# A change to a kernel

A Trainium2 kernel in Tile for eight cores. Each change is traced through the code before it is run; then its result is given, and at the end why.

## The inputs

From the reference program:

~~~python
kernel_name = 'mk_recurrent_d1_jaxref_r4_ec451e'
_drawn_inputs = setup_float32
def setup_float32(seed: int=0):
    np.random.seed(seed)
    _w = jnp.asarray
    def _L0_attn_setup():
        import jax, jax.numpy as jnp
        import numpy as np
        B, S, D = (4, 512, 256)
        key = jax.random.key(0)
        kx, kq, kk, kv = jax.random.split(key, 4)
        bound = float(np.sqrt(6.0 / (D + D)))
        return {'x': jax.random.normal(kx, (B, S, D), dtype=jnp.float32), 'WQ': jax.random.uniform(kq, (D, D), jnp.float32, -bound, bound), 'WK': jax.random.uniform(kk, (D, D), jnp.float32, -bound, bound), 'WV': jax.random.uniform(kv, (D, D), jnp.float32, -bound, bound)}
    _L0_attn_in = _L0_attn_setup()
    def _L0_ffn_setup():
        import jax, jax.numpy as jnp
        import numpy as np
        E = 8
        G = 4
        LG = 2
        TOPK = 2
        ROUTE_SCALE = 1.0
        def _grouped_mm(x, w, counts):
            counts = counts.astype(jnp.int32)
            if hasattr(jax.lax, 'ragged_dot'):
                return jax.lax.ragged_dot(x, w, counts)
            offs = jnp.cumsum(counts)
            eid = jnp.searchsorted(offs, jnp.arange(x.shape[0]), side='right')
            oh = jax.nn.one_hot(eid, w.shape[0], dtype=x.dtype)
            return jnp.einsum('nd,ne,edh->nh', x, oh, w)
        key = jax.random.key(0)
        ks = jax.random.split(key, 8)
        bs, slen, dim, hid, shid = (2, 512, 256, 128, 256)
        std = 0.02
        return {'x': jax.random.normal(ks[0], (bs, slen, dim), jnp.float32), 'w_gate': jax.random.normal(ks[1], (E, dim), jnp.float32) * std, 'w1': jax.random.normal(ks[2], (E, dim, hid), jnp.float32) * std, 'w2': jax.random.normal(ks[3], (E, hid, dim), jnp.float32) * std, 'w3': jax.random.normal(ks[4], (E, dim, hid), jnp.float32) * std, 'sw1': jax.random.normal(ks[5], (shid, dim), jnp.float32) * std, 'sw2': jax.random.normal(ks[6], (dim, shid), jnp.float32) * std, 'sw3': jax.random.normal(ks[7], (shid, dim), jnp.float32) * std, 'expert_bias': jnp.zeros((E,), jnp.float32)}
    _L0_ffn_in = _L0_ffn_setup()
    _d = {'L0_attn_x': _L0_attn_in['x'], 'L0_attn_WQ': _L0_attn_in['WQ'], 'L0_attn_WK': _L0_attn_in['WK'], 'L0_attn_WV': _L0_attn_in['WV'], 'L0_ffn_w_gate': _L0_ffn_in['w_gate'], 'L0_ffn_w1': _L0_ffn_in['w1'], 'L0_ffn_w2': _L0_ffn_in['w2'], 'L0_ffn_w3': _L0_ffn_in['w3'], 'L0_ffn_sw1': _L0_ffn_in['sw1'], 'L0_ffn_sw2': _L0_ffn_in['sw2'], 'L0_ffn_sw3': _L0_ffn_in['sw3'], 'L0_ffn_expert_bias': _L0_ffn_in['expert_bias']}
    _x0 = _d['L0_attn_x']
    _d['L0_attn_x'] = jax.random.normal(jax.random.fold_in(jax.random.key(0), 1), (8, 512, 256), dtype=_x0.dtype)
    del _x0
    return _d
def setup_float32(seed=0):
    import zlib
    import numpy as np
    out = dict(_drawn_inputs(seed))
    spreads = {'L0_ffn_expert_bias': (0.0, 0.8)}
    factors = {'L0_attn_WQ': 8.0,
     'L0_attn_WK': 8.0,
     'L0_attn_WV': 8.0,
     'L0_ffn_w_gate': 8.0,
     'L0_ffn_w1': 8.0,
     'L0_ffn_w2': 8.0,
     'L0_ffn_w3': 8.0,
     'L0_ffn_sw1': 8.0,
     'L0_ffn_sw2': 8.0,
     'L0_ffn_sw3': 8.0}
    for name, (base, spread) in spreads.items():
        noise = np.random.default_rng([zlib.crc32(name.encode()), seed]).standard_normal(out[name].shape)
        drawn = base * np.exp(spread * noise) if base else spread * noise
        out[name] = jnp.asarray(drawn.astype(out[name].dtype))
    for name, factor in factors.items():
        out[name] = (out[name] * factor).astype(out[name].dtype)
    return out
def setup_inputs():
    return {k: jnp.asarray(v).astype(jnp.bfloat16) for k, v in setup_float32(0).items()}
~~~

## The kernel

This version passes the check below.

~~~python
from contextlib import ExitStack
from concourse import bass, mybir
from concourse.libnrt import (
    PhysicalAddress,
    get_dma_mask_from_physical,
    logical_to_physical_core_id,
)
from concourse.masks import make_causal_mask, make_identity
BF = mybir.dt.bfloat16
F32 = mybir.dt.float32
AF = mybir.ActivationFunctionType
OP = mybir.AluOpType
AX = mybir.AxisListType
ET = mybir.EngineType
GROUPS = [list(range(8))]
BIG = 1e30
PADV = -3e38
def input_shard_spec():
    every = ("core_a", "core_b", "hbm")
    return {
        "L0_attn_x": (every, None, None),
        "L0_ffn_sw1": (every, None),
        "L0_ffn_sw2": (every, None),
        "L0_ffn_sw3": (every, None),
        "L0_ffn_w1": (every, None, None),
        "L0_ffn_w3": (every, None, None),
    }
def view(ap, off, dims):
    return bass.AP(ap.tensor, ap.offset + off, [list(ap.ap[0])] + [list(d) for d in dims])
def kernel(tc, ins, outs):
    nc = tc.nc
    x = ins["L0_attn_x"]
    out = outs[0]
    dma, act, dve, pe, pool = nc.sync, nc.scalar, nc.vector, nc.tensor, nc.gpsimd
    with ExitStack() as es:
        sb = es.enter_context(tc.sbuf_pool(name="sb", bufs=1))
        mm = es.enter_context(tc.psum_pool(name="mm", bufs=8))
        es.enter_context(tc.manual_schedule(engines={ET.PE, ET.Activation, ET.DVE, ET.Pool}))
        def T(name, shape, dt=BF):
            return sb.tile(shape, dt, name=name)
        def pmm():
            return mm.tile([128, 512], F32, name="mm_t")
        def ptp():
            return pmm()[:].bitcast(BF)[:, 0:512]
        xt = [T(f"xt{i}", [128, 2, 256]) for i in range(2)]
        xr = x[0].rearrange("(h t p) d -> h p t d", h=2, p=128)
        WQ, WK, WV = (T(n, [128, 2, 256]) for n in ("WQ", "WK", "WV"))
        sw = T("sw", [96, 256])
        w13 = T("w13", [128, 2, 2, 128])
        w2 = T("w2", [128, 8, 256])
        wg = T("wg", [8, 256])
        bias = T("bias", [128, 8])
        def wload(eng, t, key):
            eng.dma_start(out=t[:], in_=ins[key].rearrange("(k p) n -> p k n", p=128))
        dma.dma_start(out=xt[0][:], in_=xr[0])
        pool.dma_start(out=wg[:], in_=ins["L0_ffn_w_gate"][:, :])
        act.dma_start(out=xt[1][:], in_=xr[1])
        wload(dma, WQ, "L0_attn_WQ")
        wload(dma, WK, "L0_attn_WK")
        for i, key in enumerate(("L0_ffn_sw1", "L0_ffn_sw3", "L0_ffn_sw2")):
            dma.dma_start(out=sw[32 * i:32 * i + 32, :], in_=ins[key][:, :])
        wload(dma, WV, "L0_attn_WV")
        for i, key in enumerate(("L0_ffn_w1", "L0_ffn_w3")):
            dma.dma_start(out=w13[:, :, i, :], in_=ins[key][0].rearrange("(p k) h -> p k h", k=2))
        act.preload_act_table_set("natural_log_exp_and_others")
        def expert_loads():
            dve.memset(w2[0:1, 0, 0:1], 0.0)
            dma.dma_start(out=w2[:], in_=ins["L0_ffn_w2"].rearrange("g h d -> h g d"))
        def xtile(t):
            return xt[t // 2][:, t % 2, :]
        ones = T("ones", [128, 512])
        dve.memset(ones[:], 1.0)
        ident = T("ident", [128, 128])
        make_identity(nc, ident[:])
        eps = T("eps", [128, 1], F32)
        pool.memset(eps[:], 1e-5)
        pool.dma_start(out=bias[:], in_=ins["L0_ffn_expert_bias"][:].partition_broadcast(128))
        warm = pmm()
        def spin(n, cols=512):
            for _ in range(n):
                pe.matmul(warm[:, 0:cols], lhsT=ones[:, 0:128], rhs=ones[:, 0:cols], start=True, stop=True)
        spin(5)
        gp = T("gp", [128, 4, 22], F32)
        dve.memset(gp[:], PADV)
        Lg = T("Lg", [128, 4, 4, 7])
        dve.memset(Lg[:], -1.5)
        eidx = T("eidx", [128, 8], F32)
        geb = T("geb", [128, 8, 9])
        dve.memset(geb[:], 1.0)
        sel8 = T("sel8", [64, 8])
        zero64 = T("zero64", [64, 8], F32)
        dve.memset(zero64[:], 0.0)
        Z = T("Z", [128, 2, 120])
        dve.memset(Z[:], 0.0)
        with nc.allow_low_precision("0/1 selection"):
            dve.tensor_reduce(out=sel8[:], in_=ident[0:64, 0:64].rearrange("p (r e) -> p e r", e=8), axis=AX.X, op=OP.add)
        TRI = T("TRI", [64, 8], F32)
        dve.tensor_tensor_scan(out=TRI[:], data0=sel8[:], data1=zero64[:], initial=0.0, op0=OP.add, op1=OP.add)
        a8 = T("a8", [8, 8, 256])
        recv = T("recv", [64, 1], F32)
        swall = T("swall", [128, 8, 192])
        AB = T("AB", [64, 256])
        Rall = T("Rall", [128, 9, 16])
        pool.memset(Rall[:], 0.0)
        ev = [T(f"ev{q}", [128, 8, 256]) for q in range(4)]
        cc = es.enter_context(
            tc.collective(replica_groups=GROUPS, shared_outs=[a8[:], recv[:], Rall[:], swall[:], AB[:]] + [e[:] for e in ev], sems=11)
        )
        pos = T("pos", [128, 8], F32)
        soff = T("soff", [8, 8], F32)
        cmask = T("cmask", [128, 128])
        bcon = T("bcon", [128, 3, 4], F32)
        def pool_constants():
            pool.iota(eidx[:], pattern=[[1, 8]], base=0, channel_multiplier=0, allow_small_or_imprecise_dtypes=True)
            pool.iota(pos[:], pattern=[[256, 4], [1, 2]], base=0, channel_multiplier=2, allow_small_or_imprecise_dtypes=True)
            pool.iota(soff[:], pattern=[[-128, 8]], base=0, channel_multiplier=0, allow_small_or_imprecise_dtypes=True)
            pool.affine_select(out=soff[:], in_=soff[:], compare_op=OP.is_equal, fill=0.0, base=0, pattern=[[0, 8]],
                               channel_multiplier=1)
            make_causal_mask(nc, cmask[:], mask_val=-BIG)
            pool.tensor_copy(bcon[:, 1:3, :], view(bias[:], 0, [[1, 2], [2, 4]]))
            pool.tensor_tensor(out=bcon[:, 0, :], in0=bcon[:, 1, :], in1=bcon[:, 2, :], op=OP.add)
        def k2(ap):
            return ap.rearrange("p (k s) -> p k s", k=2)
        def bc8(ap4):
            return ap4.unsqueeze(2).to_broadcast([128, 4, 8])
        ps = {}
        def copy(eng, d, src):
            (eng.copy if eng is act else eng.tensor_copy)(d, src)
        def evict_half(d, key, m, eng):
            copy(eng, d[:, m, :], k2(ps[key])[:, m, :])
        def evict(d, key, eng):
            copy(eng, d[:], k2(ps[key]))
        st = T("st", [128, 4, 6], F32)
        mv = T("mv", [128, 4, 2], F32)
        vep = T("vep", [128, 4], F32)
        rstd = T("rstd", [128, 4], F32)
        xn = [T(f"xn{t}", [128, 256]) for t in range(4)]
        sq = T("sq", [128, 256])
        def stats(tiles):
            for t in tiles:
                dve.bn_stats(out=st[:, t, :], in_=xtile(t))
            for t in tiles:
                dve.bn_aggr(out=mv[:, t, :], in_=st[:, t, :])
        def stats_act(t, step):
            if step == 0:
                act.activation(out=sq[:], in_=xtile(t), func=AF.Copy, scale=1.0 / 256, accum_out=mv[:, t, 0:1])
            if step == 1:
                act.activation(out=sq[:], in_=xtile(t), func=AF.Square, scale=-1.0, bias=mv[:, t, 0:1], accum_out=mv[:, t, 1:2])
        def inv_std(h):
            s = slice(2 * h, 2 * h + 2)
            if h == 1:
                act.activation(out=vep[:, 2:3], in_=mv[:, 2, 1:2], func=AF.Ln, bias=eps[:])
                act.activation(out=vep[:, 3:4], in_=mv[:, 3, 1:2], func=AF.Ln, bias=eps[:], scale=1.0 / 256)
            else:
                act.activation(out=vep[:, s], in_=mv[:, s, 1], func=AF.Ln, bias=eps[:])
            act.activation(out=rstd[:, s], in_=vep[:, s], func=AF.Exp, scale=-0.5)
        def norm(t, eng):
            eng.tensor_scalar(out=xn[t][:], in0=xtile(t), scalar1=mv[:, t, 0:1], scalar2=rstd[:, t:t + 1],
                              op0=OP.subtract, op1=OP.mult)
        xnT = [T(f"xnT{h}", [128, 2, 256]) for h in range(2)]
        WT = [T(f"WT{i}", [128, 2, 256]) for i in range(2)]
        swm = T("swm", [128, 192])
        wgs = T("wgs", [128, 2, 8])
        def trans4(key, src):
            p = ps[key] = ptp()
            for a in range(2):
                for k in range(2):
                    o = k * 256 + a * 128
                    pe.transpose(p[:, o:o + 128], src[a][:, k * 128:(k + 1) * 128], ident[:])
        def xntrans(h):
            trans4(f"xnT{h}", [xn[2 * h][:], xn[2 * h + 1][:]])
        def swtrans():
            p = ps["sw"] = ptp()
            for k in range(2):
                pe.transpose(p[:, k * 96:(k + 1) * 96], sw[:, k * 128:(k + 1) * 128], ident[0:96, 0:96])
        def send_shared():
            inc = cc.remote_dma_broadcast_einops(swall[:], swm[:], remote_sem=cc.sems[7], repeat="R p f -> S p R f")
            cc.wait_inc(cc.sems[7], inc, acquire=[swall[:]])
        def wtrans(key, w):
            trans4(key, [w[:, 0, :], w[:, 1, :]])
        def wgtrans():
            p = ps["wg"] = ptp()
            for k in range(2):
                pe.transpose(p[:, k * 8:k * 8 + 8], wg[:, k * 128:(k + 1) * 128], ident[0:8, 0:8])
        def gate_weights():
            dve.tensor_copy(wgs[:], ps["wg"][:, 0:16].rearrange("p (k e) -> p k e", k=2))
        def logits(h):
            if "lg" not in ps:
                ps["lg"] = pmm()[:, 0:32]
            for t in range(2):
                o = (2 * h + t) * 8
                for k in range(2):
                    pe.matmul(ps["lg"][:, o:o + 8], lhsT=xnT[h][:, k, t * 128:(t + 1) * 128], rhs=wgs[:, k, :],
                              start=(k == 0), stop=(k == 1))
        M = T("M", [128, 2, 256])
        def qkmat():
            p = ps["M"] = pmm()
            for a in range(2):
                for n in range(2):
                    pe.matmul(p[:, a * 256:(a + 1) * 256], lhsT=WT[0][:, n, a * 128:(a + 1) * 128], rhs=WT[1][:, n, :],
                              start=(n == 0), stop=(n == 1))
        TT = [T(f"TT{h}", [128, 2, 256]) for h in range(2)]
        V = [T(f"V{h}", [128, 2, 256]) for h in range(2)]
        hT = [T(f"hT{t}", [128, 2, 128]) for t in range(4)]
        s1 = [T(f"s1{t}", [128, 2, 128]) for t in range(4)]
        def proj(key, W, h):
            p = ps[key] = pmm()[:]
            for m in range(2):
                for k in range(2):
                    pe.matmul(p[:, m * 256:(m + 1) * 256], lhsT=W(k, m), rhs=xnT[h][:, k, :],
                              start=(k == 0), stop=(k == 1))
        def queries(h):
            proj(f"TT{h}", lambda k, m: M[:, k, m * 128:(m + 1) * 128], h)
        def hidden(h, i):
            proj(f"p{i}{h}", lambda k, m: view(swall[:], 768 * m + 2 * i + k, [[6, 128]]), h)
        def values(h):
            p = ps[f"V{h}"] = pmm()[:]
            for t in range(2):
                for k in range(2):
                    pe.matmul(p[:, t * 256:(t + 1) * 256], lhsT=xnT[h][:, k, t * 128:(t + 1) * 128], rhs=WV[:, k, :],
                              start=(k == 0), stop=(k == 1))
        def part(key, t):
            return k2(ps[f"{key}{t // 2}"])[:, :, (t % 2) * 128:(t % 2 + 1) * 128]
        def hidden_silu(t):
            act.activation(out=s1[t][:], in_=part("p0", t), func=AF.Silu)
        def hidden_mult(t):
            dve.tensor_tensor(out=hT[t][:], in0=s1[t][:], in1=part("p1", t), op=OP.mult)
        P = [T(f"P{t}", [128, 512]) for t in range(4)]
        PT = [T(f"PT{t}", [128, 512]) for t in range(4)]
        nmx = T("nmx", [128, 4], F32)
        rsum = T("rsum", [128, 4], F32)
        def scores(t):
            p = ps[f"s{t}"] = pmm()
            h = t // 2
            for j in range(h + 1):
                n = 256 if j < h else (t % 2 + 1) * 128
                for m in range(2):
                    pe.matmul(p[:, j * 256:j * 256 + n], lhsT=TT[h][:, m, (t % 2) * 128:(t % 2 + 1) * 128],
                              rhs=xnT[j][:, m, 0:n], start=(m == 0), stop=(m == 1 and j < h))
            pe.matmul(p[:, t * 128:(t + 1) * 128], lhsT=ident[:], rhs=cmask[:], start=False, stop=True)
        def smax(t):
            dve.tensor_reduce(out=nmx[:, t:t + 1], in_=ps[f"s{t}"][:, 0:(t + 1) * 128], axis=AX.X, op=OP.max, negate=True)
        def sexp(t):
            n = (t + 1) * 128
            act.activation(out=P[t][:, 0:n], in_=ps[f"s{t}"][:, 0:n], func=AF.Exp, bias=nmx[:, t:t + 1],
                           accum_out=rsum[:, t:t + 1])
        def ptrans(t):
            p = ps[f"pt{t}"] = ptp()
            for j in range(t + 1):
                pe.transpose(p[:, j * 128:(j + 1) * 128], P[t][:, j * 128:(j + 1) * 128], ident[:])
        def ptcopy(t, eng):
            n = (t + 1) * 128
            (eng.copy if eng is act else eng.tensor_copy)(PT[t][:, 0:n], ps[f"pt{t}"][:, 0:n])
        mx = T("mx", [128, 4], F32)
        d2 = T("d2", [128, 4, 8], F32)
        exx = T("exx", [128, 4, 3, 4], F32)
        smx = T("smx", [128, 4], F32)
        rcs = T("rcs", [128, 4], F32)
        bs = T("bs", [128, 4, 12], F32)
        sc = T("sc", [128, 4, 8], F32)
        rg = T("rg", [128, 4, 4], F32)
        mp = T("mp", [128, 4, 8], F32)
        m8 = T("m8", [128, 4, 8], F32)
        i8 = T("i8", [128, 4, 8], mybir.dt.uint16)
        E = T("E", [128, 4, 2, 8])
        gpa = gp[:]
        def gate(step, eng=dve):
            if step == "mx":
                eng.tensor_reduce(out=mx[:], in_=ps["lg"].rearrange("p (t e) -> p t e", t=4), axis=AX.X, op=OP.max)
            if step == "d2":
                eng.tensor_tensor(out=d2[:], in0=ps["lg"].rearrange("p (t e) -> p t e", t=4), in1=bc8(mx[:]), op=OP.subtract)
            if step == "ex":
                act.activation(out=view(exx[:], 4, [[12, 4], [1, 4], [4, 2]]), in_=view(d2[:], 0, [[8, 4], [2, 4], [1, 2]]),
                               func=AF.Exp)
            if step == "gpe":
                eng.tensor_tensor(out=exx[:, :, 0, :], in0=exx[:, :, 1, :], in1=exx[:, :, 2, :], op=OP.add)
            if step == "sum":
                eng.tensor_reduce(out=smx[:], in_=exx[:, :, 1:3, :], axis=AX.XY, op=OP.add)
            if step == "bs":
                eng.tensor_tensor(out=bs[:], in0=view(bcon[:], 0, [[0, 4], [1, 12]]), in1=smx[:].unsqueeze(2).to_broadcast([128, 4, 12]),
                                  op=OP.mult)
            if step == "ss":
                eng.tensor_tensor(out=view(gp[:], 3, [[22, 4], [7, 3], [1, 4]]), in0=exx[:],
                                  in1=bs[:].rearrange("p t (b g) -> p t b g", b=3), op=OP.add)
            if step == "rc":
                eng.reciprocal(rcs[:], smx[:])
            if step == "sc":
                eng.tensor_tensor(out=view(sc[:], 0, [[8, 4], [1, 2], [2, 4]]), in0=exx[:, :, 1:3, :],
                                  in1=view(rcs[:], 0, [[1, 4], [0, 2], [0, 4]]), op=OP.mult)
            if step == "Lg":
                eng.tensor_tensor(out=Lg[:, :, :, 0:3], in0=view(gpa, 0, [[22, 4], [1, 4], [1, 3]]),
                                  in1=view(gpa, 3, [[22, 4], [1, 4], [0, 3]]), op=OP.is_ge)
                eng.tensor_tensor(out=Lg[:, :, :, 3:6], in0=view(gpa, 4, [[22, 4], [1, 4], [1, 3]]),
                                  in1=view(gpa, 3, [[22, 4], [1, 4], [0, 3]]), op=OP.is_gt)
            if step == "rg":
                eng.tensor_reduce(out=rg[:], in_=Lg[:], axis=AX.X, op=OP.add)
            if step == "mp":
                for e in range(2):
                    dve.scalar_tensor_tensor(out=view(mp[:], e, [[8, 4], [2, 4]]), in0=rg[:], scalar=-BIG,
                                             in1=view(gpa, 10 + 7 * e, [[22, 4], [1, 4]]), op0=OP.mult, op1=OP.min)
            if step == "top":
                for t in range(4):
                    dve.max(out=m8[:, t, :], in_=mp[:, t, :])
            if step == "ix":
                for t in range(4):
                    dve.max_index(out=i8[:, t, :], in_max=m8[:, t, :], in_values=mp[:, t, :])
            if step == "E":
                dve.tensor_tensor(out=E[:], in0=view(i8[:], 0, [[8, 4], [1, 2], [0, 8]]),
                                  in1=view(eidx[:], 0, [[0, 4], [0, 2], [1, 8]]), op=OP.is_equal)
        csend = T("csend", [8, 8], F32)
        def send_rows():
            inc = cc.remote_dma_broadcast_einops(a8[:], xn[0][0:8, :], remote_sem=cc.sems[0], repeat="R p f -> S p R f")
            cc.wait_inc(cc.sems[0], inc, acquire=[a8[:]])
        def counts():
            ps["cnt"] = pmm()[0:8, 0:1]
            for j in range(8):
                pe.matmul(ps["cnt"], lhsT=E[:, j // 2, j % 2, :], rhs=ones[:, 0:1], start=(j == 0), stop=(j == 7))
        def place_counts():
            dve.tensor_tensor(out=csend[:], in0=soff[:], in1=ps["cnt"].to_broadcast([8, 8]), op=OP.add)
        def send_counts():
            inc = cc.remote_dma_broadcast_einops(recv[:], csend[:].unsqueeze(2), remote_sem=cc.sems[1],
                                                 rearrange="R p S f -> S (R p) f")
            cc.wait_inc(cc.sems[1], inc, acquire=[recv[:]])
        x8 = T("x8", [128, 2, 8])
        ABm = T("ABm", [8, 256])
        B = T("B", [128, 64])
        EW = T("EW", [128, 4, 2, 8])
        G = T("G", [128, 8, 8])
        OHW = [T(f"OHW{h}", [128, 4, 64]) for h in range(2)]
        OT = [T(f"OT{h}", [64, 512]) for h in range(2)]
        S = [T(f"S{h}", [128, 4, 128]) for h in range(2)]
        H = T("H", [128, 64])
        def rows8():
            ps["x8"] = ptp()
            for k in range(2):
                pe.transpose(ps["x8"][:, k * 8:k * 8 + 8], a8[:, 0, k::2], ident[0:8, 0:8])
        def rows8_copy():
            dve.tensor_copy(x8[:], ps["x8"][:, 0:16].rearrange("p (k e) -> p k e", k=2))
        def first():
            p = ps["AB"] = pmm()[0:8, 0:256]
            for k in range(2):
                pe.matmul(p, lhsT=x8[:, k, :], rhs=w13[:, k, :, :], start=(k == 0), stop=(k == 1))
        def send_first():
            inc = cc.remote_dma_broadcast_einops(AB[:], ABm[:], remote_sem=cc.sems[8], repeat="R p f -> S (R p) f")
            cc.wait_inc(cc.sems[8], inc, acquire=[AB[:]])
        def btrans():
            p = ps["B"] = ptp()[:, 0:64]
            pe.transpose(p, AB[:, 128:256], ident[0:64, 0:64])
        def weigh(eng):
            eng.tensor_tensor(out=EW[:], in0=E[:], in1=view(sc[:], 0, [[8, 4], [0, 2], [1, 8]]), op=OP.mult)
        def thresholds():
            ps["thr"] = pmm()[:, 0:8]
            pe.matmul(ps["thr"], lhsT=recv[:].to_broadcast([64, 128]), rhs=TRI[:], start=True, stop=True)
        def segments(step):
            if step == 0:
                dve.tensor_tensor(out=geb[:, :, 1:9], in0=view(ps["thr"], 0, [[0, 8], [1, 8]]),
                                  in1=view(pos[:], 0, [[1, 8], [0, 8]]), op=OP.is_le)
            if step == 1:
                dve.tensor_tensor(out=G[:], in0=geb[:, :, 0:8], in1=geb[:, :, 1:9], op=OP.subtract)
        def onehot(h, eng):
            eng.tensor_tensor(out=view(OHW[h][:], 0, [[64, 4], [8, 8], [1, 8]]),
                              in0=view(G[:], h * 32, [[8, 4], [1, 8], [0, 8]]),
                              in1=view(EW[:], h * 32, [[8, 4], [0, 8], [1, 8]]), op=OP.mult)
        def otrans(h):
            p = ps[f"ot{h}"] = ptp()
            for j in range(4):
                pe.transpose(p[0:64, j * 128:(j + 1) * 128], OHW[h][:, j, :], ident[:])
        def otcopy(h, eng):
            (eng.copy if eng is act else eng.tensor_copy)(OT[h][:], ps[f"ot{h}"][0:64, :])
        def routed1(h):
            p = ps[f"S{h}"] = pmm()
            for j in range(4):
                pe.matmul(p[:, j * 128:(j + 1) * 128], lhsT=OT[h][:, j * 128:(j + 1) * 128], rhs=AB[:, 0:128],
                          start=True, stop=True)
        def routed_silu(h):
            act.activation(out=S[h][:], in_=ps[f"S{h}"][:].rearrange("p (j n) -> p j n", j=4), func=AF.Silu)
        def routed2():
            p = ps["C"] = pmm()[:, 0:64]
            for j in range(8):
                pe.matmul(p, lhsT=S[j // 4][:, j % 4, :], rhs=OHW[j // 4][:, j % 4, :], start=(j == 0), stop=(j == 7))
        tot = T("tot", [128, 16])
        def routed_total():
            with nc.allow_low_precision("eight terms, rounded once"):
                dve.tensor_reduce(out=tot[:], in_=Rall[:].rearrange("p r f -> p f r"), axis=AX.X, op=OP.add)
        def routed_mult():
            dve.tensor_tensor(out=H[:], in0=ps["C"], in1=B[:], op=OP.mult)
        def routed_out():
            p = ps["R"] = pmm()[:, 0:16]
            for c in range(2):
                for g in range(8):
                    pe.matmul(p[:, c * 8:c * 8 + 8], lhsT=w2[:, g, c * 128:(c + 1) * 128], rhs=H[:, 8 * g:8 * g + 8],
                              start=(g == 0), stop=(g == 7))
        def send_routed():
            for rank, to0, incs in arms([ET.Pool]):
                if rank == 0:
                    cc.wait_inc(cc.sems[2], sum(incs[1:]), acquire=[Rall[:]])
                else:
                    cc.remote_dma(Rall[:, rank, :], Rall[:, 0, :], remote_sem=cc.sems[2], local_sem=cc.sems[9], **to0)
        def arms(engines):
            for arm in tc.SwitchCoreId(engines, n=256):
                rank = arm.logical % 8
                phys = [logical_to_physical_core_id(arm.logical - rank + r, arm.node_id_4, trn_type="TRN2")
                        for r in range(8)]
                pa0 = PhysicalAddress.from_phys(phys[0])
                masks = [get_dma_mask_from_physical(p, phys[0]) for p in phys]
                yield rank, dict(pid=pa0.pnc, routing_id=pa0.rid, dma_engine_mask=masks[rank]), \
                    [m.bit_count() for m in masks]
        def settle():
            for rank, to0, incs in arms([ET.Pool]):
                if rank:
                    cc.wait_inc(cc.sems[9], incs[rank] * 6, acquire_for_writing=[Rall[:]] + [y[:] for y in yt], block_collective=True)
        gt = [T(f"gt{t}", [128, 256]) for t in range(4)]
        yt = [T(f"y{t}", [128, 256]) for t in range(4)]
        tmp = [T(f"tmp{t}", [128, 256]) for t in range(4)]
        o8 = T("o8", [8, 256])
        def attend(t):
            p = ps[f"o{t}"] = pmm()
            for j in range(t + 1):
                pe.matmul(p[:, 0:256], lhsT=PT[t][:, j * 128:(j + 1) * 128], rhs=V[j // 2][:, j % 2, :],
                          start=(j == 0), stop=(j == t))
        def sw2T(m):
            return view(swall[:], 4 + m, [[6, 256]])
        def share(t):
            p = ps[f"g{t}"] = pmm()
            for m in range(2):
                pe.matmul(p[:, 0:256], lhsT=hT[t][:, m, :], rhs=sw2T(m), start=(m == 0), stop=(m == 1))
        def share_silu(t):
            act.activation(out=gt[t][:], in_=ps[f"g{t}"][:, 0:256], func=AF.Silu)
        def weigh_out(t):
            dve.scalar_tensor_tensor(out=tmp[t][:], in0=ps[f"o{t}"][:, 0:256], scalar=rsum[:, t:t + 1], in1=gt[t][:],
                                     op0=OP.mult, op1=OP.mult)
        ot = [T(f"ov{t}", [128, 256]) for t in range(4)]
        def normalise(t):
            act.activation(out=ot[t][:], in_=ps[f"o{t}"][:, 0:256], func=AF.Copy, scale=rsum[:, t:t + 1])
        def weigh_normal(t, eng):
            eng.tensor_tensor(out=tmp[t][:], in0=ot[t][:], in1=gt[t][:], op=OP.mult)
        def add_input(t, eng):
            eng.tensor_tensor(out=yt[t][:], in0=tmp[t][:], in1=xtile(t), op=OP.add)
        order = []
        def pieces(t):
            if t == order[0]:
                return [(0, 64, cc.sems[3 + t]), (64, 128, cc.sems[10])]
            return [(0, 128, cc.sems[3 + t])]
        def send_out(t):
            order.append(t)
            landed = [order[-2]] if len(order) > 1 else []
            if len(order) == 4:
                landed.append(t)
            for rank, to0, incs in arms([ET.Pool, ET.SP]):
                if rank == 0:
                    r0 = 8 if t == 0 else 0
                    pool.dma_start(out=out[0, t * 128 + r0:(t + 1) * 128, :], in_=yt[t][r0:128, :])
                    for u in landed:
                        for a, b, sem in pieces(u):
                            cc.wait_inc(sem, sum(incs[1:]), acquire=[ev[u][a:b]])
                            dma.dma_start(out=out[1:8, u * 128 + a:u * 128 + b, :].rearrange("b p d -> p b d"),
                                          in_=ev[u][a:b, 1:8, :])
                else:
                    for a, b, sem in pieces(t):
                        cc.remote_dma(ev[t][a:b, rank, :], yt[t][a:b], remote_sem=sem, local_sem=cc.sems[9], **to0)
        g8 = T("g8", [8, 256])
        t8 = T("t8", [8, 256])
        y8 = T("y8", [8, 256])
        def attend8():
            act.activation(out=o8[:], in_=ps["o0"][0:8, 0:256], func=AF.Copy, scale=rsum[0:8, 0:1])
        def share8():
            p = ps["g8"] = pmm()[:, 0:16]
            for c in range(2):
                for m in range(2):
                    pe.matmul(p[:, c * 8:c * 8 + 8], lhsT=view(swall[:], 768 * c + 4 + m, [[6, 128]]), rhs=hT[0][:, m, 0:8],
                              start=(m == 0), stop=(m == 1))
        def first_rows(step):
            if step == 0:
                p = ps["y8"] = pmm()[0:8, 0:256]
                for c in range(2):
                    pe.matmul(p[:, c * 128:(c + 1) * 128], lhsT=tot[:, c * 8:c * 8 + 8], rhs=ident[:], start=True, stop=True)
            if step == 1:
                act.activation(out=g8[:], in_=ps["y8"], func=AF.Silu)
            if step == 2:
                dve.tensor_tensor(out=t8[:], in0=o8[:], in1=g8[:], op=OP.mult)
            if step == 3:
                dve.tensor_tensor(out=y8[:], in0=t8[:], in1=xt[0][0:8, 0, :], op=OP.add)
                for rank, to0, incs in arms([ET.SP]):
                    if rank == 0:
                        dma.dma_start(out=out[0, 0:8, :], in_=y8[:])
        pool_constants()
        stats([0, 1])
        stats_act(3, 0)
        wgtrans()
        gate_weights()
        wtrans("WQ", WQ)
        inv_std(0)
        stats([2])
        wtrans("WK", WK)
        stats_act(3, 1)
        norm(0, dve)
        spin(1, 256)
        norm(1, dve)
        swtrans()
        inv_std(1)
        evict(WT[1], "WK", dve)
        send_rows()
        xntrans(0)
        evict(WT[0], "WQ", dve)
        spin(1, 256)
        copy(act, view(swm[:], 0, [[1, 2], [2, 3], [6, 32]]), view(ps["sw"], 0, [[96, 2], [32, 3], [1, 32]]))
        norm(3, dve)
        evict(xnT[0], "xnT0", act)
        qkmat()
        send_shared()
        norm(2, dve)
        rows8()
        logits(0)
        act.mul(M[:], k2(ps["M"][:]), 1.0 / 16)
        xntrans(1)
        rows8_copy()
        first()
        evict(xnT[1], "xnT1", act)
        queries(0)
        copy(dve, ABm[:], ps["AB"])
        queries(1)
        send_first()
        evict_half(TT[0], "TT0", 0, dve)
        evict_half(TT[0], "TT0", 1, act)
        logits(1)
        evict_half(TT[1], "TT1", 0, dve)
        evict_half(TT[1], "TT1", 1, act)
        scores(0)
        scores(1)
        gate("mx")
        expert_loads()
        smax(0)
        scores(2)
        gate("d2")
        smax(1)
        gate("ex")
        scores(3)
        sexp(0)
        gate("sum")
        gate("gpe", pool)
        smax(2)
        sexp(1)
        gate("bs", pool)
        ptrans(0)
        hidden(1, 0)
        gate("ss", pool)
        smax(3)
        sexp(2)
        ptrans(1)
        hidden(1, 1)
        gate("Lg")
        sexp(3)
        ptcopy(0, dve)
        gate("rg")
        values(0)
        gate("rc")
        gate("mp")
        gate("sc", pool)
        gate("top")
        act.preload_act_table(AF.Silu)
        hidden(0, 1)
        dve.reciprocal(rsum[:], rsum[:])
        gate("ix")
        btrans()
        hidden(0, 0)
        gate("E")
        ptcopy(1, dve)
        weigh(pool)
        counts()
        evict_half(V[0], "V0", 1, dve)
        hidden_silu(0)
        place_counts()
        hidden_silu(2)
        hidden_mult(0)
        send_counts()
        hidden_silu(3)
        hidden_mult(2)
        hidden_silu(1)
        share(0)
        evict_half(V[0], "V0", 0, act)
        hidden_mult(3)
        share(2)
        share_silu(0)
        hidden_mult(1)
        thresholds()
        copy(act, B[:], ps["B"])
        attend(0)
        share_silu(2)
        attend(1)
        segments(0)
        weigh_out(0)
        attend8()
        share(1)
        share(3)
        segments(1)
        add_input(0, pool)
        share_silu(1)
        onehot(0, dve)
        values(1)
        share_silu(3)
        onehot(1, dve)
        otrans(0)
        send_out(0)
        weigh_out(1)
        evict_half(V[1], "V1", 1, act)
        otrans(1)
        evict_half(V[1], "V1", 0, act)
        otcopy(0, dve)
        ptrans(2)
        add_input(1, pool)
        ptrans(3)
        otcopy(1, dve)
        routed1(0)
        ptcopy(2, dve)
        routed1(1)
        send_out(1)
        ptcopy(3, dve)
        routed_silu(0)
        attend(2)
        routed_silu(1)
        attend(3)
        weigh_out(2)
        routed2()
        add_input(2, dve)
        share8()
        send_out(2)
        routed_mult()
        copy(act, Rall[:, 8, :], ps["g8"])
        weigh_out(3)
        routed_out()
        add_input(3, dve)
        copy(dve, Rall[:, 0, :], ps["R"])
        send_routed()
        send_out(3)
        routed_total()
        first_rows(0)
        first_rows(1)
        first_rows(2)
        first_rows(3)
        settle()
~~~

## The check

Each version is built for the chip and then run in the instruction-level simulator with its race detector on. The run must end, and the outputs must be finite and agree with the reference within bounds. A version can fail by a data race, a semaphore race, a deadlock, NaN or inf, wrong values, a read of memory that it has not written, or a refusal by the build. The simulator fills memory that was never written with NaN and refuses most reads of bytes that still belong to an earlier tile. Tile gives a tile its slot at its first write; tiles of one tag take their slots in the order in which the code first writes them, while other ready work may be reordered; a deadlock over slots is found when the kernel is built.

## Change 1, to the kernel above

~~~diff
--- before.py
+++ after.py
@@ -441,20 +441,20 @@
             if t == order[0]:
                 return [(0, 64, cc.sems[3 + t]), (64, 128, cc.sems[10])]
             return [(0, 128, cc.sems[3 + t])]
+        def land(u, incs):
+            for a, b, sem in pieces(u):
+                cc.wait_inc(sem, sum(incs[1:]), acquire=[ev[u][a:b]])
+                dma.dma_start(out=out[1:8, u * 128 + a:u * 128 + b, :].rearrange("b p d -> p b d"), in_=ev[u][a:b, 1:8, :])
         def send_out(t):
             order.append(t)
-            landed = [order[-2]] if len(order) > 1 else []
-            if len(order) == 4:
-                landed.append(t)
             for rank, to0, incs in arms([ET.Pool, ET.SP]):
                 if rank == 0:
+                    for u in order[-2:-1]:
+                        land(u, incs)
                     r0 = 8 if t == 0 else 0
-                    pool.dma_start(out=out[0, t * 128 + r0:(t + 1) * 128, :], in_=yt[t][r0:128, :])
-                    for u in landed:
-                        for a, b, sem in pieces(u):
-                            cc.wait_inc(sem, sum(incs[1:]), acquire=[ev[u][a:b]])
-                            dma.dma_start(out=out[1:8, u * 128 + a:u * 128 + b, :].rearrange("b p d -> p b d"),
-                                          in_=ev[u][a:b, 1:8, :])
+                    dma.dma_start(out=out[0, t * 128 + r0:(t + 1) * 128, :], in_=yt[t][r0:128, :])
+                    if len(order) == 4:
+                        land(t, incs)
                 else:
                     for a, b, sem in pieces(t):
                         cc.remote_dma(ev[t][a:b, rank, :], yt[t][a:b], remote_sem=sem, local_sem=cc.sems[9], **to0)
@@ -486,152 +486,148 @@
         pool_constants()
         stats([0, 1])
         stats_act(3, 0)
+        stats_act(3, 1)
+        stats([2])
         wgtrans()
-        gate_weights()
         wtrans("WQ", WQ)
         inv_std(0)
-        stats([2])
+        gate_weights()
         wtrans("WK", WK)
-        stats_act(3, 1)
+        evict(WT[0], "WQ", act)
         norm(0, dve)
         spin(1, 256)
-        norm(1, dve)
+        evict(WT[1], "WK", dve)
         swtrans()
         inv_std(1)
-        evict(WT[1], "WK", dve)
+        spin(1, 256)
         send_rows()
+        norm(1, dve)
+        copy(act, view(swm[:], 0, [[1, 2], [2, 3], [6, 32]]), view(ps["sw"], 0, [[96, 2], [32, 3], [1, 32]]))
+        qkmat()
+        norm(2, dve)
+        send_shared()
+        norm(3, dve)
         xntrans(0)
-        evict(WT[0], "WQ", dve)
-        spin(1, 256)
-        copy(act, view(swm[:], 0, [[1, 2], [2, 3], [6, 32]]), view(ps["sw"], 0, [[96, 2], [32, 3], [1, 32]]))
-        norm(3, dve)
-        evict(xnT[0], "xnT0", act)
-        qkmat()
-        send_shared()
-        norm(2, dve)
+        act.mul(M[:], k2(ps["M"][:]), 1.0 / 16)
         rows8()
-        logits(0)
-        act.mul(M[:], k2(ps["M"][:]), 1.0 / 16)
+        evict(xnT[0], "xnT0", dve)
         xntrans(1)
         rows8_copy()
+        logits(0)
+        evict(xnT[1], "xnT1", dve)
+        queries(0)
+        queries(1)
+        evict(TT[0], "TT0", act)
+        logits(1)
         first()
-        evict(xnT[1], "xnT1", act)
-        queries(0)
-        copy(dve, ABm[:], ps["AB"])
-        queries(1)
+        evict(TT[1], "TT1", act)
+        gate("mx")
+        scores(0)
+        gate("d2")
+        scores(1)
+        gate("ex")
+        smax(0)
+        copy(act, ABm[:], ps["AB"])
+        scores(2)
+        gate("gpe", pool)
+        gate("sum")
+        expert_loads()
+        sexp(0)
+        smax(1)
         send_first()
-        evict_half(TT[0], "TT0", 0, dve)
-        evict_half(TT[0], "TT0", 1, act)
-        logits(1)
-        evict_half(TT[1], "TT1", 0, dve)
-        evict_half(TT[1], "TT1", 1, act)
-        scores(0)
-        scores(1)
-        gate("mx")
-        expert_loads()
-        smax(0)
-        scores(2)
-        gate("d2")
-        smax(1)
-        gate("ex")
         scores(3)
-        sexp(0)
-        gate("sum")
-        gate("gpe", pool)
+        gate("bs", dve)
+        sexp(1)
         smax(2)
-        sexp(1)
-        gate("bs", pool)
         ptrans(0)
-        hidden(1, 0)
         gate("ss", pool)
         smax(3)
+        ptrans(1)
         sexp(2)
-        ptrans(1)
-        hidden(1, 1)
+        hidden(0, 0)
+        gate("rc")
+        gate("sc", pool)
         gate("Lg")
         sexp(3)
-        ptcopy(0, dve)
+        ptrans(2)
         gate("rg")
-        values(0)
-        gate("rc")
+        hidden(0, 1)
         gate("mp")
-        gate("sc", pool)
+        ptcopy(0, act)
         gate("top")
         act.preload_act_table(AF.Silu)
-        hidden(0, 1)
         dve.reciprocal(rsum[:], rsum[:])
+        hidden(1, 0)
         gate("ix")
-        btrans()
-        hidden(0, 0)
+        hidden(1, 1)
         gate("E")
         ptcopy(1, dve)
         weigh(pool)
         counts()
-        evict_half(V[0], "V0", 1, dve)
+        ptcopy(2, dve)
         hidden_silu(0)
+        values(0)
         place_counts()
-        hidden_silu(2)
+        hidden_silu(1)
         hidden_mult(0)
         send_counts()
+        values(1)
         hidden_silu(3)
+        hidden_mult(1)
+        hidden_silu(2)
+        share(0)
+        evict(V[0], "V0", act)
+        hidden_mult(3)
         hidden_mult(2)
-        hidden_silu(1)
-        share(0)
-        evict_half(V[0], "V0", 0, act)
-        hidden_mult(3)
-        share(2)
+        thresholds()
         share_silu(0)
-        hidden_mult(1)
-        thresholds()
-        copy(act, B[:], ps["B"])
+        share(3)
+        evict(V[1], "V1", act)
+        segments(0)
         attend(0)
-        share_silu(2)
-        attend(1)
-        segments(0)
+        share(1)
+        segments(1)
         weigh_out(0)
         attend8()
-        share(1)
-        share(3)
-        segments(1)
-        add_input(0, pool)
+        attend(1)
+        onehot(0, pool)
+        share(2)
         share_silu(1)
-        onehot(0, dve)
-        values(1)
+        add_input(0, dve)
+        ptrans(3)
+        onehot(1, dve)
+        share_silu(2)
+        send_out(0)
+        otrans(0)
+        weigh_out(1)
         share_silu(3)
-        onehot(1, dve)
-        otrans(0)
-        send_out(0)
-        weigh_out(1)
-        evict_half(V[1], "V1", 1, act)
         otrans(1)
-        evict_half(V[1], "V1", 0, act)
-        otcopy(0, dve)
-        ptrans(2)
-        add_input(1, pool)
-        ptrans(3)
+        otcopy(0, act)
+        attend(2)
+        add_input(1, dve)
         otcopy(1, dve)
+        ptcopy(3, act)
+        btrans()
+        send_out(1)
         routed1(0)
-        ptcopy(2, dve)
+        weigh_out(2)
+        copy(act, B[:], ps["B"])
         routed1(1)
-        send_out(1)
-        ptcopy(3, dve)
         routed_silu(0)
-        attend(2)
+        attend(3)
+        add_input(2, dve)
+        send_out(2)
         routed_silu(1)
-        attend(3)
-        weigh_out(2)
-        routed2()
-        add_input(2, dve)
         share8()
-        send_out(2)
-        routed_mult()
         copy(act, Rall[:, 8, :], ps["g8"])
         weigh_out(3)
+        routed2()
+        add_input(3, dve)
+        routed_mult()
+        send_out(3)
         routed_out()
-        add_input(3, dve)
         copy(dve, Rall[:, 0, :], ps["R"])
         send_routed()
-        send_out(3)
         routed_total()
         first_rows(0)
         first_rows(1)
~~~

### Trace

1. The diff in order.
 - `land(u, incs)` is new. It holds the old wait and the old `out[1:8]` store, and touches `ev`, `cc.sems[3+t]`, `cc.sems[10]` and the SP queue.
 - In `send_out`, `landed` gives way to `order[-2:-1]` before the own-row store and `land(t, incs)` after the fourth. The own-row store moves from `pool.dma_start` to `dma.dma_start`.
 - The schedule is reordered throughout, touching the eight slots of tag `mm_t`. Some calls change engine: `evict(WT[0])` to act, both `xnT` evictions to dve, `gate("bs", dve)`, `onehot(0, pool)`, `otcopy(0, act)`, `ptcopy(0, act)`, `ptcopy(3, act)`, `add_input` 0 and 1 to dve. Half evictions become whole ones.
 - `send_out(3)` now precedes `send_routed()`.

2. `order[-2:-1]` by hand. First call: order is [0] and the slice clamps to empty, so nothing lands. Second: [0,1] gives [0], and `pieces(0)` matches `order[0]`, so `sems[3]` covers rows 0–63 and `sems[10]` rows 64–127. Third: [1]. Fourth: [2], then `land(3)`. Each tile lands once, as before, and each semaphore has one wait for `sum(incs[1:])`. Senders use the same `pieces(t)`, with `order` already appended, so the counts agree.

3. Does the moved store lose an order? `out=out[0, t * 128 + r0:(t + 1) * 128, :]` reads `yt[t]`, written by `add_input(t, dve)` earlier in the code; Tile carries that dependency to the SP queue. Rows 0–7 of tile 0 are left to `first_rows(3)`, and `land` writes only `out[1:8]`. The destinations are disjoint. The operands are SBUF and DRAM with the same dtype, so no cast calls for the GpSimd queue.

4. Could `send_out(3)` before `send_routed` lock cores together? Rank 0 then waits for tiles 2 and 3 of ranks 1–7. Those ranks send after their own `add_input`, which needs `attend`, `share` and `swall`, all fed by exchanges earlier than `send_out(0)`. None of it needs rank 0's routed sum. Ranks 1–7 reach `send_routed` after their sends, and rank 0's wait on `sems[2]` follows. No cycle closes.

5. `settle` waits for `incs[rank] * 6` on `sems[9]`. Per nonzero rank, two pieces for tile 0, one each for tiles 1, 2 and 3, and one routed send make 6. The new order leaves the total unchanged.

6. PSUM slots, with a tile counted live until its last reader in code order.
 - `warm`, `wg`, `WQ` make 3; `gate_weights` frees `wg`; `WK` makes 3; both evictions leave `warm`. `sw` makes 2, and the second single spin ends `warm`.
 - `M` and `xnT0` follow after `sw` is copied; `act.mul` frees `M`; `x8` joins `xnT0`; then `xnT1`, `lg`, `TT0`, `TT1` reach 3.
 - After `AB`, the set is lg, AB, TT1, then s0. `gate("d2")` ends `lg`; the ABm copy ends `AB`; s1, s2, s3 are 3.

7. The crowded middle: s2, s3, pt0, pt1 are 4. `sexp(2)` frees one and `hidden(0,0)` takes one; `sexp(3)` frees s3. pt2 and p10 give pt0, pt1, p00, pt2, p10 = 5. `ptcopy(0)` leaves 4; p01 and p11 make 6; `ptcopy(1)` 5; `cnt` 6; `ptcopy(2)` 5; V0 6. `place_counts` ends `cnt` and `hidden_silu(1)` ends p00 before V1, giving 5. The peak is 6 of 8 and every last reader counted as free precedes the next first write, so PE never waits for a later instruction.

8. The tail: g0, V1, thr are 3; then g3, o0, g1 after silu and segments. With o1 and g2 it is 4, then pt3 makes 5 or fewer as `share_silu(1)` has passed. ot0, ot1, o2 replace freed g and o tiles. B, S0, S1, o3, g8, C come later with readers between. Eight are not reached.

9. Moved reads in the front part. `stats_act(3, 1)` now directly follows step 0 on act and reads `mv[:, 3, 0:1]` just accumulated. The queue order alone does not make that visible: the Trainium skill's VectorE page reports a ScalarE accumulator read stale as the next op's operand without a semaphore. Tile records the write through `accum_out` and the read through `bias`, and supplies the wait. `inv_std(1)` needs tiles 2 and 3 and comes after both. `xntrans(0)` follows norms 0 and 1; `xntrans(1)` follows norms 2 and 3. `send_rows` follows `norm(0)`, and `qkmat` follows both WT evictions.

10. `logits(0)` needs `wgs` and `xnT0`, both earlier. `first` follows `rows8_copy`; `send_first` follows the ABm copy. In the gate, `ex` precedes `gpe` and `sum`; `sum` precedes `bs`; `bs` and `gpe` precede `ss`; `ss` precedes `Lg`; `rc` precedes `sc`; and `sc` and `E` precede `weigh`. All are written first.

11. Attention and sharing. The `rsum` reciprocal follows `sexp(3)`. `ptrans(2)` follows `sexp(2)`. `attend(2)` finds PT2 and both V tiles; `attend(3)` follows `ptcopy(3, act)`. `share(3)` follows `hidden_mult(3)`, `share(1)` follows mult 1, `share(2)` mult 2. Each `weigh_out(t)` has `share_silu(t)` before it, and `weigh_out(3)` comes after `attend(3)`.

12. Routed path. `onehot(0, pool)` reads G and EW, both in SBUF and written before, so the GpSimd ban on PSUM is respected. `otrans`, `otcopy` and `routed1` keep that order. `btrans` reads AB after `send_first` acquired it, and `copy(act, B[:], ps["B"])` precedes `routed_mult`. `copy(act, Rall[:, 8, :], ps["g8"])`, then slot 0, precede `send_routed`.

13. PSUM operands. Moved engines reading PSUM are only act and dve, and two-input dve ops keep one PSUM input. In the `lg` bank, logits(1) raises its start flag after logits(0)'s groups have stopped. That clears bits, not data, as the Trainium skill's PSUM page says, so the first half survives until `gate("mx")`.

14. Activation tables. Ln, Square and Exp all precede `act.preload_act_table(AF.Silu)`; later act work is Silu and copies. The arithmetic itself is unchanged: `bs` on dve is the same fp32 multiply.

15. Weighing: no fault follows from the printed lines. The riskiest new access is the reordered landing with SP carrying own-row stores, closed by `cc.wait_inc(sem, sum(incs[1:]), acquire=[ev[u][a:b]])` just before each store. The internals of `cc.wait_inc` are not printed, which leaves a small doubt. The forecast is that the version passes.

Verdict before the run: it passes the check (chance of passing: 86 in 100).

### Result

The version passed the check.

## Why change 1 passed

A near version read memory that it had not written, or went out of bounds:

~~~text
concourse.bass_interp.WorkerFailure: Worker process crashed during simulation: 1 (exit code 1), 2 (exit code 1), 3 (exit code 1), 4 (exit code 1), 5 (exit code 1), 6 (exit code 1), 7 (exit code 1), 8 (exit code 1)
Worker 1 raised RuntimeError: Attempt to read data for sbuf tensor rcs_214 (id: 82) accessed memory that's uninitialized
(The other workers' errors are in this exception's `raised`, and on stderr.)
~~~

From that version to this one:

~~~diff
--- before.py
+++ after.py
@@ -542,5 +542,4 @@
         ptrans(0)
         gate("ss", pool)
-        gate("sc", pool)
         smax(3)
         ptrans(1)
@@ -548,4 +547,5 @@
         hidden(0, 0)
         gate("rc")
+        gate("sc", pool)
         gate("Lg")
         sexp(3)
~~~

The place that could most easily have broken is the reordered gate chain, where steps go to different engines. `gate("sc", pool)` reads `rcs` through `in1=view(rcs[:], 0, [[1, 4], [0, 2], [0, 4]])`, and the only writer is `eng.reciprocal(rcs[:], smx[:])` in `gate("rc")`. The version has `gate("rc")` and then `gate("sc", pool)`, so the write precedes the read in code and Tile makes Pool wait for the DVE result.

The near version had `gate("sc", pool)` straight after `gate("ss", pool)`, ahead of `gate("rc")`. No earlier write of `rcs` existed, so no dependency held the read, and its run stopped on "sbuf tensor rcs_214 ... accessed memory that's uninitialized". The differing lines move only that call.

The deciding rule comes from the message and the code: a read with no earlier write in the code has nothing to wait for.

The rest holds as well. `order[-2:-1]` plus `land(t, incs)` lands each tile once. The `mm_t` tiles live at once peak at 6 of 8. `cc.wait_inc` in `land` only declares the gain, so each `out[1:8]` store waits through `acquire=[ev[u][a:b]]`. Whether a chip run agrees is not run.

The trace in hindsight. The forecast was right. Step 10 decided it: it states "`rc` precedes `sc`", the very order the near version lacked. Recounted: six live PSUM tiles at the peak in step 7, six increments in step 5 (two pieces, three single tiles, one routed send), one landing per tile in step 2.

Step 4 is loose in "Rank 0 then waits for tiles 2 and 3": `cc.wait_inc` there holds no engine, and the SP stores reading `ev` wait. Its conclusion of no cycle stands.

Step 15 named the landing as riskiest, while the near version's failure lay in the gate order. Its doubt about `cc.wait_inc` is settled: in `land` it is a declaration, and the pass shows no hang in the simulator.

To carry over. When a hand-written schedule is reordered across engines, check for each moved step that every buffer it reads, such as `rcs`, is written by an earlier call in the code, since a read placed before its only writer gets no dependency to wait on.
